# Rotary attention: lags of the softmax-transpose, value and output-copy stages and the step of the output projection

A Trainium2 kernel in raw Bass, reviewed for correctness before it was run.

## The reference

~~~python
import numpy as np
import jax
import jax.numpy as jnp
def _softmax(x, axis=-1):
    return jax.nn.softmax(x, axis=axis)
def _gelu(x):
    return jax.nn.gelu(x, approximate=True)
def _silu(x):
    return jax.nn.silu(x)
def _sigmoid(x):
    return jax.nn.sigmoid(x)
def _layernorm(x, axis=-1, eps=1e-05):
    m = jnp.mean(x, axis=axis, keepdims=True)
    v = jnp.var(x, axis=axis, keepdims=True)
    return (x - m) / jnp.sqrt(v + eps)
def _scatter_add(tgt, idx, src, axis=0):
    return tgt.at[idx].add(src)
def _segment_sum(src, seg, n):
    return jax.ops.segment_sum(src, seg, n)
kernel_name = 'mk_hybrid_d1_jaxref_r8_50ffb7'
def setup_inputs(seed: int=0):
    np.random.seed(seed)
    _w = jnp.asarray
    def _L0_attn_a_setup():
        import jax, jax.numpy as jnp
        import numpy as np
        import math
        NUM_BUCKETS = 32
        MAX_DISTANCE = 128
        HEADS = 16
        D_MODEL = 128
        def _relative_position_bucket(rel_pos, num_buckets=NUM_BUCKETS, max_distance=MAX_DISTANCE):
            n = jnp.maximum(-rel_pos, 0)
            max_exact = num_buckets // 2
            is_small = n < max_exact
            val_large = max_exact + (jnp.log(jnp.maximum(n, 1).astype(jnp.float32) / max_exact) / math.log(max_distance / max_exact) * (num_buckets - max_exact)).astype(jnp.int32)
            val_large = jnp.minimum(val_large, num_buckets - 1)
            return jnp.where(is_small, n, val_large)
        key = jax.random.key(seed)
        ks = jax.random.split(key, 7)
        d = D_MODEL
        s = 1.0 / math.sqrt(d)
        x = jax.random.normal(ks[0], (2, 256, d), dtype=jnp.float32)
        Wq = jax.random.normal(ks[1], (d, d), dtype=jnp.float32) * s
        Wk = jax.random.normal(ks[2], (d, d), dtype=jnp.float32) * s
        Wv = jax.random.normal(ks[3], (d, d), dtype=jnp.float32) * s
        Wo = jax.random.normal(ks[4], (d, d), dtype=jnp.float32) * s
        bo = jnp.zeros((d,), dtype=jnp.float32)
        rel_emb = jax.random.normal(ks[5], (NUM_BUCKETS, HEADS), dtype=jnp.float32) * 0.02
        return {'x': x, 'Wq': Wq, 'Wk': Wk, 'Wv': Wv, 'Wo': Wo, 'bo': bo, 'rel_emb': rel_emb}
    _L0_attn_a_in = _L0_attn_a_setup()
    def _L0_attn_b_setup():
        import jax, jax.numpy as jnp
        import numpy as np
        HEADS = 16
        DIM_HEAD = 64
        ROT_DIM = 32
        SCALE = DIM_HEAD ** (-0.5)
        def _rope(x):
            n = x.shape[2]
            inv_freq = 1.0 / 10000.0 ** (jnp.arange(0, ROT_DIM, 2, dtype=jnp.float32) / ROT_DIM)
            ang = jnp.arange(n, dtype=jnp.float32)[:, None] * inv_freq[None, :]
            cos, sin = (jnp.cos(ang), jnp.sin(ang))
            x_rot, x_pass = (x[..., :ROT_DIM], x[..., ROT_DIM:])
            x1 = x_rot[..., 0::2]
            x2 = x_rot[..., 1::2]
            y1 = x1 * cos - x2 * sin
            y2 = x2 * cos + x1 * sin
            y = jnp.stack([y1, y2], axis=-1).reshape(x_rot.shape)
            return jnp.concatenate([y, x_pass], axis=-1)
        key = jax.random.key(seed)
        ks = jax.random.split(key, 5)
        b, n, d = (4, 256, 128)
        inner = HEADS * DIM_HEAD
        return {'queries': jax.random.normal(ks[0], (b, n, d), jnp.float32), 'Wq': jax.random.normal(ks[1], (d, inner), jnp.float32) * d ** (-0.5), 'Wkv': jax.random.normal(ks[2], (d, 2 * inner), jnp.float32) * d ** (-0.5), 'Wout': jax.random.normal(ks[3], (inner, d), jnp.float32) * inner ** (-0.5), 'bout': jnp.zeros((d,), jnp.float32)}
    _L0_attn_b_in = _L0_attn_b_setup()
    def _L0_ffn_setup():
        import jax, jax.numpy as jnp
        import numpy as np
        B, S, D = (4, 512, 128)
        E, F_EXP = (16, 256)
        F_C = 2.0
        F_SH = 256
        key = jax.random.key(seed)
        ks = jax.random.split(key, 8)
        s = 0.02
        return {'hidden_states': jax.random.normal(ks[0], (B, S, D), jnp.float32), 'gate_w': jax.random.normal(ks[1], (E, D), jnp.float32) * s, 'Wg': jax.random.normal(ks[2], (E, F_EXP, D), jnp.float32) * s, 'Wu': jax.random.normal(ks[3], (E, F_EXP, D), jnp.float32) * s, 'Wd': jax.random.normal(ks[4], (E, D, F_EXP), jnp.float32) * s, 'Ws_g': jax.random.normal(ks[5], (F_SH, D), jnp.float32) * s, 'Ws_u': jax.random.normal(ks[6], (F_SH, D), jnp.float32) * s, 'Ws_d': jax.random.normal(ks[7], (D, F_SH), jnp.float32) * s}
    _L0_ffn_in = _L0_ffn_setup()
    _d = {'L0_attn_a_x': _L0_attn_a_in['x'], 'L0_attn_a_Wq': _L0_attn_a_in['Wq'], 'L0_attn_a_Wk': _L0_attn_a_in['Wk'], 'L0_attn_a_Wv': _L0_attn_a_in['Wv'], 'L0_attn_a_Wo': _L0_attn_a_in['Wo'], 'L0_attn_a_bo': _L0_attn_a_in['bo'], 'L0_attn_a_rel_emb': _L0_attn_a_in['rel_emb'], 'L0_attn_b_Wq': _L0_attn_b_in['Wq'], 'L0_attn_b_Wkv': _L0_attn_b_in['Wkv'], 'L0_attn_b_Wout': _L0_attn_b_in['Wout'], 'L0_attn_b_bout': _L0_attn_b_in['bout'], 'L0_ffn_gate_w': _L0_ffn_in['gate_w'], 'L0_ffn_Wg': _L0_ffn_in['Wg'], 'L0_ffn_Wu': _L0_ffn_in['Wu'], 'L0_ffn_Wd': _L0_ffn_in['Wd'], 'L0_ffn_Ws_g': _L0_ffn_in['Ws_g'], 'L0_ffn_Ws_u': _L0_ffn_in['Ws_u'], 'L0_ffn_Ws_d': _L0_ffn_in['Ws_d']}
    _x0 = _d['L0_attn_a_x']
    _d['L0_attn_a_x'] = jax.random.normal(jax.random.fold_in(jax.random.key(seed), 1), (16, 256, 128), dtype=_x0.dtype)
    del _x0
    return _d
def reference(L0_attn_a_x, L0_attn_a_Wq, L0_attn_a_Wk, L0_attn_a_Wv, L0_attn_a_Wo, L0_attn_a_bo, L0_attn_a_rel_emb, L0_attn_b_Wq, L0_attn_b_Wkv, L0_attn_b_Wout, L0_attn_b_bout, L0_ffn_gate_w, L0_ffn_Wg, L0_ffn_Wu, L0_ffn_Wd, L0_ffn_Ws_g, L0_ffn_Ws_u, L0_ffn_Ws_d):
    def _L0_attn_a_ref(x, Wq, Wk, Wv, Wo, bo, rel_emb):
        import jax, jax.numpy as jnp
        import numpy as np
        import math
        NUM_BUCKETS = 32
        MAX_DISTANCE = 128
        HEADS = 16
        D_MODEL = 128
        def _relative_position_bucket(rel_pos, num_buckets=NUM_BUCKETS, max_distance=MAX_DISTANCE):
            n = jnp.maximum(-rel_pos, 0)
            max_exact = num_buckets // 2
            is_small = n < max_exact
            val_large = max_exact + (jnp.log(jnp.maximum(n, 1).astype(jnp.float32) / max_exact) / math.log(max_distance / max_exact) * (num_buckets - max_exact)).astype(jnp.int32)
            val_large = jnp.minimum(val_large, num_buckets - 1)
            return jnp.where(is_small, n, val_large)
        b, n, d = x.shape
        h = HEADS
        dh = d // h
        scale = dh ** (-0.5)
        q = (x @ Wq).reshape(b, n, h, dh).transpose(0, 2, 1, 3)
        k = (x @ Wk).reshape(b, n, h, dh).transpose(0, 2, 1, 3)
        v = (x @ Wv).reshape(b, n, h, dh).transpose(0, 2, 1, 3)
        sim = jnp.einsum('bhid,bhjd->bhij', q, k) * scale
        pos = jnp.arange(n, dtype=jnp.int32)
        rel_pos = pos[None, :] - pos[:, None]
        buckets = _relative_position_bucket(rel_pos)
        bias = rel_emb[buckets]
        sim = sim + jnp.transpose(bias, (2, 0, 1))[None]
        mask_value = -jnp.finfo(sim.dtype).max
        causal_mask = jnp.triu(jnp.ones((n, n), dtype=bool), k=1)
        sim = jnp.where(causal_mask[None, None], mask_value, sim)
        attn = jax.nn.softmax(sim, axis=-1)
        out = jnp.einsum('bhij,bhjd->bhid', attn, v)
        out = out.transpose(0, 2, 1, 3).reshape(b, n, d)
        return out @ Wo + bo
    def _L0_attn_b_ref(queries, Wq, Wkv, Wout, bout):
        import jax, jax.numpy as jnp
        import numpy as np
        HEADS = 16
        DIM_HEAD = 64
        ROT_DIM = 32
        SCALE = DIM_HEAD ** (-0.5)
        def _rope(x):
            n = x.shape[2]
            inv_freq = 1.0 / 10000.0 ** (jnp.arange(0, ROT_DIM, 2, dtype=jnp.float32) / ROT_DIM)
            ang = jnp.arange(n, dtype=jnp.float32)[:, None] * inv_freq[None, :]
            cos, sin = (jnp.cos(ang), jnp.sin(ang))
            x_rot, x_pass = (x[..., :ROT_DIM], x[..., ROT_DIM:])
            x1 = x_rot[..., 0::2]
            x2 = x_rot[..., 1::2]
            y1 = x1 * cos - x2 * sin
            y2 = x2 * cos + x1 * sin
            y = jnp.stack([y1, y2], axis=-1).reshape(x_rot.shape)
            return jnp.concatenate([y, x_pass], axis=-1)
        b, n, _ = queries.shape
        q = queries @ Wq
        kv = queries @ Wkv
        k, v = jnp.split(kv, 2, axis=-1)
        split_heads = lambda t: t.reshape(b, n, HEADS, DIM_HEAD).transpose(0, 2, 1, 3)
        q, k, v = (split_heads(q), split_heads(k), split_heads(v))
        q, k = (_rope(q), _rope(k))
        sim = jnp.einsum('bhid,bhjd->bhij', q, k) * SCALE
        attn = jax.nn.softmax(sim, axis=-1)
        out = jnp.einsum('bhij,bhjd->bhid', attn, v)
        out = out.transpose(0, 2, 1, 3).reshape(b, n, HEADS * DIM_HEAD)
        return out @ Wout + bout
    def _L0_ffn_ref(hidden_states, gate_w, Wg, Wu, Wd, Ws_g, Ws_u, Ws_d):
        import jax, jax.numpy as jnp
        import numpy as np
        B, S, D = (4, 512, 128)
        E, F_EXP = (16, 256)
        F_C = 2.0
        F_SH = 256
        b, s, d = hidden_states.shape
        e = gate_w.shape[0]
        cap = int(s * F_C / e)
        logits = jnp.einsum('bsd,ed->bse', hidden_states, gate_w)
        scores = jax.nn.softmax(logits, axis=-1).transpose(0, 2, 1)
        topk_w, topk_idx = jax.lax.top_k(scores, cap)
        x_tok = jnp.take_along_axis(hidden_states[:, None, :, :], topk_idx[..., None], axis=2)
        g = jnp.einsum('becd,efd->becf', x_tok, Wg)
        u = jnp.einsum('becd,efd->becf', x_tok, Wu)
        h = jax.nn.gelu(g, approximate=False) * u
        eo = jnp.einsum('becf,edf->becd', h, Wd) * topk_w[..., None]
        offs = (jnp.arange(b) * s)[:, None, None]
        flat_idx = (topk_idx + offs).reshape(-1)
        flat = jnp.zeros((b * s, d), hidden_states.dtype)
        flat = flat.at[flat_idx].add(eo.reshape(-1, d))
        out = flat.reshape(b, s, d)
        gs = jnp.einsum('bsd,fd->bsf', hidden_states, Ws_g)
        us = jnp.einsum('bsd,fd->bsf', hidden_states, Ws_u)
        shared = jnp.einsum('bsf,df->bsd', jax.nn.gelu(gs, approximate=False) * us, Ws_d)
        return out + shared
    x = L0_attn_a_x
    x = x + _L0_attn_a_ref(_layernorm(x, axis=-1), L0_attn_a_Wq, L0_attn_a_Wk, L0_attn_a_Wv, L0_attn_a_Wo, L0_attn_a_bo, L0_attn_a_rel_emb)
    x = x + _L0_ffn_ref(_layernorm(x, axis=-1), L0_ffn_gate_w, L0_ffn_Wg, L0_ffn_Wu, L0_ffn_Wd, L0_ffn_Ws_g, L0_ffn_Ws_u, L0_ffn_Ws_d)
    x = x + _L0_attn_b_ref(_layernorm(x, axis=-1), L0_attn_b_Wq, L0_attn_b_Wkv, L0_attn_b_Wout, L0_attn_b_bout)
    x = x + _L0_ffn_ref(_layernorm(x, axis=-1), L0_ffn_gate_w, L0_ffn_Wg, L0_ffn_Wu, L0_ffn_Wd, L0_ffn_Ws_g, L0_ffn_Ws_u, L0_ffn_Ws_d)
    return x
_drawn_inputs = setup_inputs
def setup_inputs(seed=0):
    import zlib
    import numpy as np
    out = dict(_drawn_inputs(seed))
    spreads = {'L0_attn_a_bo': (0.0, 0.1), 'L0_attn_b_bout': (0.0, 0.1)}
    factors = {'L0_attn_a_rel_emb': 8.0,
     'L0_ffn_gate_w': 8.0,
     'L0_ffn_Wg': 8.0,
     'L0_ffn_Wu': 8.0,
     'L0_ffn_Wd': 8.0,
     'L0_ffn_Ws_g': 3.611,
     'L0_ffn_Ws_u': 3.548,
     'L0_ffn_Ws_d': 3.559}
    for name, (base, spread) in spreads.items():
        noise = np.random.default_rng([zlib.crc32(name.encode()), seed]).standard_normal(out[name].shape)
        drawn = base * np.exp(spread * noise) if base else spread * noise
        out[name] = jnp.asarray(drawn.astype(out[name].dtype))
    for name, factor in factors.items():
        out[name] = (out[name] * factor).astype(out[name].dtype)
    return out
~~~

## The kernel before

This version passed the check below.

Parts that the change does not touch are left out, as marked.

~~~python
import math
from contextlib import ExitStack, contextmanager
import numpy as np
import concourse.bass as bass
from concourse import mybir
F32 = mybir.dt.float32
F32R = mybir.dt.float32r
BF16 = mybir.dt.bfloat16
ALU = mybir.AluOpType
ACT = mybir.ActivationFunctionType
AX = mybir.AxisListType
NB = 16
N = 256
D = 128
NH = 2
NT = NB * NH
EPS = 1e-5
BIG = 1.0e38
@contextmanager
def semaphores(nc, tag, names):
    held = {n: nc.alloc_semaphore(tag + n) for n in names.split()}
    yield held
# ... lines 23 to 58 left out
def causal_attention(nc, ctx, x, ident, x_in, wq, wk, wv, wo, bo, rel_emb, buckets):
    H, DH = 16, 8
    GROUPS, GH = 4, 4
    SCALE = DH ** -0.5
    LT, LP, LN_ = 3, 6, 8
    PARTS = [(0, 2), (1, 1), (2, 0), (0, 1), (1, 0), (0, 0)]
    RUNS = [(5, 1), (3, 2), (0, 3)]
    place_of = lambda side, p: p if side == 0 else 2 - p
    KR = DH * len(PARTS)
    def sb(name, shape, dt=F32):
        return ctx.enter_context(nc.sbuf_tensor("a_" + name, shape, dt))
    def bank(name):
        return ctx.enter_context(nc.psum_tensor("a_" + name, [128, 512], F32))
# ... lines 72 to 93 left out
    parts = nc.dram_tensor("a_parts", (2, 2, 3, DH, H, N), BF16)
    SKEW = 8
    scratch = nc.dram_tensor("a_bias_by_distance", (SKEW, H, 384), F32)
    S, PT = [bank("S0"), bank("S1")], [bank("PT0"), bank("PT1")]
    OT, ON, QK, M = bank("OT"), bank("ON"), bank("QK"), bank("M")
# ... lines 99 to 103 left out
    N_EV_ACT = 4
    DRAIN = 14
    B_STEP, W_STEP = 10, 12
    X_STEP = 1
    LOOPS = (NB - 2) // 2
# ... lines 109 to 196 left out
    def _(pe):
# ... lines 198 to 248 left out
        TB = (0, 128, 256)
# ... lines 250 to 283 left out
        def iteration(b, par, attend, prep):
            for step in range(H if attend else DRAIN):
                if attend:
                    scores(b, par, step)
                n, h = lagged(b, step, LT)
                if real(n) and (attend or step < LT):
                    transpose_p(n, h)
                n, h = lagged(b, step, LP)
                if h % 4 == 3 and real(n) and (attend or step < LP):
                    attend_v(n, par if step >= LP else 1 - par, h // 4)
                n, h = lagged(b, step, LN_)
                if h % 4 == 3 and real(n) and (attend or step < LN_):
# ... lines 296 to 308 left out
    def _(act):
# ... lines 310 to 352 left out
        def iteration(b, par, attend, prep):
            for step in range(H if attend else DRAIN):
                if step == X_STEP + 4 and prep:
                    prep_d(b + 1)
                n, h = lagged(b, step, LT)
                if ev_act(h) and real(n) and (attend or step < LT):
                    copy_p(n, h)
                if attend:
                    exps(b, step)
                n, h = lagged(b, step, LP)
                if h % 4 == 3 and real(n) and (attend or step < LP):
                    copy_o(n, h // 4)
                if prep:
# ... lines 366 to 376 left out
    def _(dve):
# ... lines 378 to 455 left out
        def iteration(b, par, attend, prep):
            for step in range(H if attend else DRAIN):
                if attend:
                    add_bias(b, step)
                if step == X_STEP + 3 and prep:
                    prep_c(b + 1)
                n, h = lagged(b, step, LT)
                if not ev_act(h) and real(n) and (attend or step < LT):
                    copy_p(n, h)
                n, h = lagged(b, step, LN_)
# ... lines 466 to 489 left out
def expert_choice_ffn(nc, tag, x, ident, gate_w, wg, wu, wd, ws_g, ws_u, ws_d, slots):
    E, F, CAP = 16, 256, 32
    FT = F // 128
    EC = E * CAP
    JE = 128 // CAP
    NJ = E // JE
    BG = 128 // E
    NG = NB // BG
    with ExitStack() as ctx:
        def sb(name, shape, dt=F32):
            return ctx.enter_context(nc.sbuf_tensor(tag + name, shape, dt))
# ... lines 501 to 510 left out
        with ExitStack() as mid:
            eo_all = mid.enter_context(nc.sbuf_tensor(tag + "eo_all", [128, NB, NJ, D], F32))
            eo = [mid.enter_context(nc.sbuf_tensor(tag + f"eo{u}", [128, NB * CAP // 128, D], F32)) for u in range(2)]
            moved = mid.enter_context(semaphores(nc, tag, "moved0 moved1"))
            with ExitStack() as sub:
                xg_hi = sub.enter_context(nc.sbuf_tensor(tag + "xg_hi", [128, E, NB, CAP], F32R))
                xg_lo = sub.enter_context(nc.sbuf_tensor(tag + "xg_lo", [128, E, NB, CAP], F32R))
# ... lines 518 to 524 left out
def normalise_and_share(nc, tag, ctx, x, ident, gate_w, ws_g, ws_u, ws_d, slots, logits, xn_all, slot, E, F, FT, CAP):
    sb = lambda name, shape, dt=F32: ctx.enter_context(nc.sbuf_tensor(tag + name, shape, dt))
    bank = lambda name: ctx.enter_context(nc.psum_tensor(tag + name, [128, 512], F32))
    C = 2 * F + E
# ... lines 529 to 537 left out
    XT, G, U = ([bank(n + str(u)) for u in range(2)] for n in ("XT", "G", "U"))
    L, Y = bank("L"), bank("Y")
# ... lines 540 to 542 left out
    DEPTH, LEAD = 5, 6
# ... lines 544 to 661 left out
def route(nc, tag, ctx, ident, logits, weight, place, E, CAP, BG, NG):
    sb = lambda name, shape, dt=F32: ctx.enter_context(nc.sbuf_tensor(tag + name, shape, dt))
# ... lines 664 to 668 left out
    W = [ctx.enter_context(nc.psum_tensor(tag + f"W{g}", [128, 512], F32)) for g in range(NG)]
    P = [ctx.enter_context(nc.psum_tensor(tag + f"P{g}", [128, 512], F32)) for g in range(NG)]
# ... lines 671 to 732 left out
class ExpertWeights:
    SETS, SPLITS = 4, 2
    EARLY = 2
    def __init__(self, nc, tag, ctx, wg, wu, wd, F, FT):
        sb = lambda name, shape, dt=F32: ctx.enter_context(nc.sbuf_tensor(tag + name, shape, dt))
# ... lines 738 to 755 left out
def gather(nc, tag, ctx, xn_all, place, slot, xg_hi, xg_lo, weights, E, CAP):
    sb = lambda name, shape, dt=F32: ctx.enter_context(nc.sbuf_tensor(tag + name, shape, dt))
    bank = lambda name: ctx.enter_context(nc.psum_tensor(tag + name, [128, 512], F32))
# ... lines 759 to 761 left out
    XH, XL = ([bank(n + str(u)) for u in range(2)] for n in ("XH", "XL"))
    s = ctx.enter_context(semaphores(nc, tag, "hi lo hot got outh outl"))
    blk = ctx.enter_context(nc.Block())
    DEPTH, LEAD = 2, 4
# ... lines 766 to 824 left out
def experts(nc, tag, ctx, xg_hi, xg_lo, weights, eo, eo_all, moved, E, F, FT, CAP):
    S = NB * CAP
    ST = S // 128
    UNROLL = 4
    sb = lambda name, shape, dt=F32: ctx.enter_context(nc.sbuf_tensor(tag + name, shape, dt))
    bank = lambda name: ctx.enter_context(nc.psum_tensor(tag + name, [128, 512], F32))
    w_hi, w_lo, w_down = weights.w_hi, weights.w_lo, weights.w_down
    act_g = sb("act_g", [128, FT, S])
    hid = [sb(f"hid{u}", [128, FT, S]) for u in range(2)]
    G, U, Y = ([bank(n + str(t)) for t in range(2)] for n in ("G", "U", "Y"))
    s = ctx.enter_context(semaphores(nc, tag, "gu gel hid y eo"))
    blk = ctx.enter_context(nc.Block())
    def turns(eng, iteration):
        for e in range(UNROLL):
            iteration(e, e, 0)
        with eng.Fori(1, E // UNROLL) as i:
            for u in range(UNROLL):
                iteration(UNROLL * i + u, u, i)
        iteration(E, 0, E // UNROLL)
    def half_count(e, u, i):
        return (UNROLL // 2) * i + u // 2 + 1
    @blk.sync
    def _(sp):
        def load(e, u, i):
            a, c = values(sp, e, e - 3)
            need(sp, weights.s["w_lo"], c)
            weights.load_gates(sp, a, u)
            need(sp, s["y"], c)
            weights.load_down(sp, a, u)
        def iteration(e, u, i):
            if not (isinstance(e, int) and e + 2 >= E):
                load(e + 2, (u + 2) % UNROLL, i + (u + 2) // UNROLL)
            if not (isinstance(e, int) and e == 0):
                v, = values(sp, e)
                sp.wait_ge(s["eo"], v)
                move_rows(sp, eo, eo_all, moved, CAP, (u - 1) % UNROLL, i - 1 if u == 0 else i)
        for e in range(UNROLL):
            iteration(e, e, 0)
        with sp.Fori(1, E // UNROLL - 1) as i:
            for u in range(UNROLL):
                iteration(UNROLL * i + u, u, i)
        for e in range(E - UNROLL, E):
            iteration(e, e % UNROLL, E // UNROLL - 1)
    @blk.scalar
    def _(act):
        def iteration(e, u, i):
            if within(e, E) and not (isinstance(e, int) and e < weights.EARLY):
                act.wait_ge(s["gu"], FT * (e - 1))
                weights.split_high(act, u, i)
            e, u = e - 1, (u - 1) % UNROLL
            if within(e, E):
                for t in range(FT):
                    act.wait_ge(s["gu"], FT * e + t + 1)
                    need(act, s["hid"], FT * (e - 1) + t + 1)
                    nc.scalar.activation(act_g[:, t, :], G[t][:, :], ACT.Gelu).then_inc(s["gel"], 1)
        turns(act, iteration)
    @blk.gpsimd
    def _(pool):
        def iteration(e, u, i):
            if within(e, E) and not (isinstance(e, int) and e < weights.EARLY):
                weights.split_low(pool, e, u)
        turns(pool, iteration)
    @blk.vector
    def _(dve):
        def down(e, u, i):
            dve.wait_ge(s["y"], e + 1)
            n = half_count(e, u, i)
            need(dve, moved[f"moved{u % 2}"], 64 * (n - 1))
            nc.vector.tensor_copy(eo[u % 2][:, :, :], Y[u % 2][:, :].rearrange("p (t d) -> p t d", t=ST)).then_inc(s["eo"], 1)
        def iteration(e, u, i):
            if not (isinstance(e, int) and e == 0):
                e1, u1 = e - 1, (u - 1) % UNROLL
                for t in range(FT):
                    dve.wait_ge(s["gel"], FT * e1 + t + 1)
                    need(dve, s["y"], e1 - 1)
                    nc.vector.tensor_tensor(hid[u1 % 2][:, t, :], act_g[:, t, :], U[t][:, :], ALU.mult).then_inc(s["hid"], 1)
            if not (isinstance(e, int) and e < 2):
                u2 = (u - 2) % UNROLL
                down(e - 2, u2, i - 1 if u < 2 else i)
        turns(dve, iteration)
        down(E - 1, UNROLL - 1, E // UNROLL - 1)
    @blk.tensor
    def _(pe):
        def down(e, u, i):
            pe.wait_ge(s["hid"], FT * (e + 1))
            pe.wait_ge(weights.s[f"wd{u}"], 16 * (i + 1))
            need(pe, s["eo"], e - 1)
            for st in range(ST):
                for t in range(FT):
                    last = nc.tensor.matmul(Y[u % 2][:, D * st:D * st + D], hid[u % 2][:, t, 128 * st:128 * st + 128],
                                            w_down[u][:, t, :], start=(t == 0), stop=(t == FT - 1))
            last.then_inc(s["y"], 1)
        def iteration(e, u, i):
            if within(e, E):
                pe.wait_ge(weights.s["w_lo"], e + 1)
                hi = xg_hi[:, bass.ds(e, 1), :, :].rearrange("p a b c -> p (a b c)")
                lo = xg_lo[:, bass.ds(e, 1), :, :].rearrange("p a b c -> p (a b c)")
                for t in range(FT):
                    need(pe, s["hid"], FT * (e - 1) + t + 1)
                    for k, bank_ in enumerate((G[t], U[t])):
                        cols = slice(128 * t, 128 * t + 128)
                        nc.tensor.matmul(bank_[:, :], w_hi[u % 2][:, k, cols], hi, start=True, stop=False)
                        nc.tensor.matmul(bank_[:, :], w_hi[u % 2][:, k, cols], lo, start=False, stop=False)
                        last = nc.tensor.matmul(bank_[:, :], w_lo[u % 2][:, k, cols], hi, start=False, stop=True)
                    last.then_inc(s["gu"], 1)
            if not (isinstance(e, int) and e == 0):
                down(e - 1, (u - 1) % UNROLL, i - 1 if u == 0 else i)
        turns(pe, iteration)
def combine(nc, tag, ctx, x, ident, place, weight, slot, eo, eo_all, moved, E, CAP, NJ):
    sb = lambda name, shape, dt=F32: ctx.enter_context(nc.sbuf_tensor(tag + name, shape, dt))
    bank = lambda name: ctx.enter_context(nc.psum_tensor(tag + name, [128, 512], F32))
    hot = [sb(f"hot{u}", [128, NH, E, CAP]) for u in range(2)]
    mix = [sb(f"mix{u}", [128, NH, E, CAP]) for u in range(2)]
    mix_t = [sb(f"mix_t{u}", [128, NJ, N]) for u in range(2)]
    T = [[bank(f"T{u}{k}") for k in range(2)] for u in range(2)]
    Y = [bank(f"Y{u}") for u in range(2)]
    s = ctx.enter_context(semaphores(nc, tag, "hot mix t0 t1 ta tv y xadd"))
    blk = ctx.enter_context(nc.Block())
    DEPTH, LEAD = 4, 6
    @blk.sync
    def _(sp):
        move_rows(sp, eo, eo_all, moved, CAP, (E - 1) % 4, (E - 1) // 4)
    @blk.gpsimd
    def _(pool):
        def iteration(it, par):
            if within(it, NB):
                pool.wait_ge(s["hot"], it + 1)
                need(pool, s["t1"], it - 1)
                w = weight[:, :, bass.ds(it, 1), :].rearrange("p t a e -> p t e a").broadcast_to([128, NH, E, CAP])
                nc.gpsimd.tensor_tensor(mix[par][:, :, :, :], hot[par][:, :, :, :], w, ALU.mult).then_inc(s["mix"], 1)
        pipelined(pool, iteration, NB, DEPTH, LEAD)
    @blk.vector
    def _(dve):
        def iteration(it, par):
            if within(it, NB):
                need(dve, s["mix"], it - 1)
                for half in range(NH):
                    last = is_in_slot(nc, hot[par][:, half, :, :], place, slot, half, it, E, CAP)
                last.then_inc(s["hot"], 1)
            b = it - 2
            if within(b, NB):
                dve.wait_ge(s["t1"], b + 1)
                need(dve, s["y"], b - 1)
                nc.vector.tensor_copy(mix_t[par][:, 2:4, :], T[par][1][:, :].rearrange("p (j s) -> p j s", j=2)).then_inc(s["tv"], 1)
            b = it - 4
            if within(b, NB):
                dve.wait_ge(s["y"], b + 1)
                nc.vector.tensor_tensor(x[:, bass.ds(2 * b, NH), :], x[:, bass.ds(2 * b, NH), :],
                                        Y[par][:, 0:N].rearrange("p (t d) -> p t d", t=NH), ALU.add).then_inc(s["xadd"], 1)
        pipelined(dve, iteration, NB, DEPTH, LEAD)
    @blk.scalar
    def _(act):
        def iteration(it, par):
            b = it - 2
            if within(b, NB):
                act.wait_ge(s["t0"], b + 1)
                need(act, s["y"], b - 1)
                nc.scalar.copy(mix_t[par][:, 0:2, :], T[par][0][:, :].rearrange("p (j s) -> p j s", j=2)).then_inc(s["ta"], 1)
        pipelined(act, iteration, NB, DEPTH, LEAD)
    @blk.tensor
    def _(pe):
        def iteration(it, par):
            b = it - 1
            if within(b, NB):
                pe.wait_ge(s["mix"], b + 1)
                for k, (freed, signal) in enumerate((("ta", "t0"), ("tv", "t1"))):
                    need(pe, s[freed], b - 1)
                    for j in range(2 * k, 2 * k + 2):
                        for half in range(NH):
                            at = N * (j % 2) + 128 * half
                            last = nc.tensor.transpose(
                                T[1 - par][k][:, at:at + 128],
                                mix[1 - par][:, half, 4 * j:4 * j + 4, :].rearrange("p e c -> p (e c)"), ident[:, :])
                    last.then_inc(s[signal], 1)
            b = it - 3
            if isinstance(b, int) and b == 0:
                for u in range(2):
                    pe.wait_ge(moved[f"moved{u}"], 64 * E // 2)
            if within(b, NB):
                pe.wait_ge(s["ta"], b + 1)
                pe.wait_ge(s["tv"], b + 1)
                need(pe, s["xadd"], b - 1)
                for half in range(NH):
                    for j in range(NJ):
                        rows = eo_all[:, bass.ds(b, 1), j, :].rearrange("p a d -> p (a d)")
                        last = nc.tensor.matmul(Y[1 - par][:, D * half:D * half + D],
                                                mix_t[1 - par][:, j, 128 * half:128 * half + 128], rows,
                                                start=(j == 0), stop=(j == NJ - 1))
                last.then_inc(s["y"], 1)
        pipelined(pe, iteration, NB, DEPTH, LEAD)
def rotary_attention(nc, ctx, x, ident, wqk, wv, wout, bout, cos, sin):
    H, DH = 16, 64
    PAIRS = H // 2
    W = 2 * N
    LI, LS, LT, LP, LO = 1, 2, 3, 6, 7
    def sb(name, shape, dt=F32):
        return ctx.enter_context(nc.sbuf_tensor("b_" + name, shape, dt))
    def bank(name):
        return ctx.enter_context(nc.psum_tensor("b_" + name, [128, 512], F32))
    CW = 3 * H * DH
    VC = 2 * H * DH
    FIRST = 512
    W_PARTS = (slice(0, FIRST), slice(FIRST, VC), slice(VC, CW))
    w_in, w_hi, w_lo = sb("w_in", [128, CW]), sb("w_hi", [128, CW], F32R), sb("w_lo", [128, CW], F32R)
    w_out = sb("w_out", [128, PAIRS, D])
    b_all = sb("b_all", [128, D])
    turn_c, turn_s = sb("turn_c", [128, W]), sb("turn_s", [128, W])
    stat, mv, rstd = sb("stat", [128, NH, 6]), sb("mv", [128, NH, 2]), sb("rstd", [128, 2, NH])
    gate, consts = sb("gate", [128, 1]), sb("consts", [128, 2])
    xn = sb("xn", [128, NH, D])
    xt_hi, xt_lo = sb("xt_hi", [128, N], F32R), sb("xt_lo", [128, N], F32R)
    swapped = [sb(f"swapped{u}", [128, W]) for u in range(2)]
    scaled = [sb(f"scaled{u}", [128, W]) for u in range(2)]
    turned = sb("turned", [128, W])
    qk = [sb(f"qk{u}", [128, W]) for u in range(2)]
    qk_hi, qk_lo = sb("qk_hi", [128, PAIRS, W], F32R), sb("qk_lo", [128, PAIRS, W], F32R)
    v = [sb(f"v{u}", [128, NH, H * DH]) for u in range(2)]
    prob = [sb(f"prob{n}", [128, 2, N]) for n in range(8)]
    prob_t = [sb(f"prob_t{n}", [128, 2, N]) for n in range(4)]
    shift, total, r_sum = sb("shift", [128, 4, 2]), sb("total", [128, 4, 2]), sb("r_sum", [128, 4, 2])
    o_t = sb("o_t", [128, PAIRS, N])
    S, PT = [bank("S0"), bank("S1")], [bank("PT0"), bank("PT1")]
    OT, QK, VY = [bank("OT0"), bank("OT1")], bank("QK"), bank("VY")
    names = ("w0_loaded w1_loaded w2_loaded c_loaded hi split ready prep mv veps rstd xn xb xt xth xtl qkp sw tu qk qh ql vp vs "
             "sc mx ex tr pt rc sc_even sc_odd ot o y xadd")
    s = ctx.enter_context(semaphores(nc, "b_", names))
    LOOPS = (NB - 2) // 2
    DRAIN = 10
    def stepper(eng, iteration):
        iteration(0, 0, True, True)
        with eng.Fori(0, LOOPS) as i:
            for u in range(2):
                iteration(2 * i + 1 + u, (1 + u) % 2, True, True)
        iteration(NB - 1, (NB - 1) % 2, True, False)
        iteration(NB, NB % 2, False, False)
    def lagged(b, step, lag):
        return (b, step - lag) if step >= lag else (b - 1, step - lag + H)
    def due(b, step, lag, attend):
        n, h = lagged(b, step, lag)
        return (n, h) if (not isinstance(n, int) or n >= 0) and (attend or step < lag) else None
    def projected(b, step, lag, prep):
        at = step - lag
        if at % 2 == 0:
            return None
        if at < 5:
            return (b, PAIRS - 2 + at // 2) if within(b, NB) else None
        return (b + 1, at // 2 - 2) if prep else None
    LR, LH = 1, 3
    X_STEP = 4
    V_STEPS = (10, 12, 14, 15)
    Y_STEP = 8
    blk = ctx.enter_context(nc.Block())
    @blk.sync
    def _(sp):
        sp.dma_start(w_in[:, 0:FIRST], wqk[:, 0:FIRST]).then_inc(s["w0_loaded"], 16)
        sp.dma_start(w_in[:, FIRST:VC], wqk[:, FIRST:VC]).then_inc(s["w1_loaded"], 16)
        sp.dma_start(w_in[:, VC:CW], wv).then_inc(s["w2_loaded"], 16)
        sp.dma_start(turn_c[:, :], cos).then_inc(s["c_loaded"], 16)
        sp.dma_start(turn_s[:, :], sin).then_inc(s["c_loaded"], 16)
        sp.dma_start(w_out[:, :, :], wout.rearrange("(t p) d -> p t d", p=128)).then_inc(s["c_loaded"], 16)
        sp.dma_start(b_all[:, :], bout.rearrange("(a d) -> a d", a=1).broadcast_to([128, D])).then_inc(s["c_loaded"], 16)
    @blk.gpsimd
    def _(pool):
        nc.gpsimd.memset(consts[:, 0:1], EPS)
        nc.gpsimd.memset(consts[:, 1:2], -0.5).then_inc(s["ready"], 1)
        pool.wait_ge(s["ready"], 1)
        def prep_r(b):
            pool.wait_ge(s["mv"], b + 1)
            rstd_tiles(nc, pool, mv, consts, rstd, s["veps"], b + 1).then_inc(s["rstd"], 1)
        def prep_x(b):
            pool.wait_ge(s["xn"], b + 1)
            nc.gpsimd.tensor_tensor(x[:, bass.ds(2 * b, 2), :], x[:, bass.ds(2 * b, 2), :],
                                    b_all[:, :].rearrange("p (a d) -> p a d", a=1).broadcast_to([128, NH, D]),
                                    ALU.add).then_inc(s["xb"], 1)
        def rotate(b, p):
            pool.wait_ge(s["sw"], PAIRS * b + p + 1)
            need(pool, s["qk"], PAIRS * b + p)
            nc.gpsimd.tensor_tensor(turned[:, :], swapped[p % 2][:, :], turn_s[:, :], ALU.mult).then_inc(s["tu"], 1)
            pool.wait_ge(s["tu"], PAIRS * b + p + 1)
            need(pool, s["ql"], PAIRS * b + p - 1)
            nc.gpsimd.tensor_tensor(qk[p % 2][:, :], scaled[p % 2][:, :], turned[:, :], ALU.add).then_inc(s["qk"], 1)
        def scale(b, h):
            pool.wait_ge(s["rc"], H * b + h + 1)
            r = r_sum[:, h % 4, :].rearrange("p (t a) -> p t a", a=1).broadcast_to([128, NH, N])
            nc.gpsimd.tensor_tensor(prob[h % 8][:, :, :], prob[h % 8][:, :, :], r, ALU.mult).then_inc(s["sc_even"], 2)
        prep_r(0)
        pool.wait_ge(s["c_loaded"], 64)
        prep_x(0)
        for p in range(PAIRS - 3):
            rotate(0, p)
        def iteration(b, par, attend, prep):
            for step in range(H if attend else DRAIN):
                if (nh := due(b, step, LS, attend)) is not None and nh[1] % 2 == 0:
                    scale(*nh)
                if (pq := projected(b, step, LR, prep)) is not None:
                    rotate(*pq)
                if prep and step == 0:
                    prep_r(b + 1)
                if prep and step == 2:
                    prep_x(b + 1)
        stepper(pool, iteration)
    @blk.tensor
    def _(pe):
        def transpose_x(b):
            pe.wait_ge(s["xn"], b + 1)
            need(pe, s["sw"], PAIRS * b)
            for half in range(NH):
                last = nc.tensor.transpose(QK[:, 128 * half:128 * half + 128], xn[:, half, :], ident[:, :])
            last.then_inc(s["xt"], 1)
        def project(b, p, bank=QK, banks=1):
            pe.wait_ge(s["xtl"], b + 1)
            need(pe, s["sw"], PAIRS * b + p + 1 - banks)
            for k in range(2):
                out, cols = bank[:, N * k:N * k + N], slice(128 * (2 * p + k), 128 * (2 * p + k) + 128)
                nc.tensor.matmul(out, w_hi[:, cols], xt_hi[:, :], start=True, stop=False)
                nc.tensor.matmul(out, w_hi[:, cols], xt_lo[:, :], start=False, stop=False)
                last = nc.tensor.matmul(out, w_lo[:, cols], xt_hi[:, :], start=False, stop=True)
            last.then_inc(s["qkp"], 1)
        def project_v(b, c):
            pe.wait_ge(s["xtl"], b + 1)
            need(pe, s["vs"], 4 * b + c)
            if c == 0:
                need(pe, s["xadd"], b - 1)
            rows = slice(128 * (c // 2), 128 * (c // 2) + 128)
            cols = slice(VC + 512 * (c % 2), VC + 512 * (c % 2) + 512)
            nc.tensor.matmul(VY[:, :], xt_hi[:, rows], w_hi[:, cols], start=True, stop=False)
            nc.tensor.matmul(VY[:, :], xt_lo[:, rows], w_hi[:, cols], start=False, stop=False)
            nc.tensor.matmul(VY[:, :], xt_hi[:, rows], w_lo[:, cols], start=False, stop=True).then_inc(s["vp"], 1)
        def scores(b, h):
            pe.wait_ge(s["ql"], PAIRS * b + h // 2 + 1)
            need(pe, s["ex"], H * b + h - 1)
            rows = slice(DH * (h % 2), DH * (h % 2) + DH)
            for t in range(NH):
                out, q, k = S[h % 2][:, N * t:N * t + N], slice(128 * t, 128 * t + 128), slice(N, W)
                nc.tensor.matmul(out, qk_hi[rows, h // 2, q], qk_hi[rows, h // 2, k], start=True, stop=False)
                nc.tensor.matmul(out, qk_hi[rows, h // 2, q], qk_lo[rows, h // 2, k], start=False, stop=False)
                last = nc.tensor.matmul(out, qk_lo[rows, h // 2, q], qk_hi[rows, h // 2, k], start=False, stop=True)
            last.then_inc(s["sc"], 1)
        def transpose_p(b, h):
            pe.wait_ge(s[("sc_even", "sc_odd")[h % 2]], H * b + h + 2 - h % 2)
            need(pe, s["pt"], H * b + h - 1)
            for t in range(NH):
                for kt in range(NH):
                    last = nc.tensor.transpose(PT[h % 2][:, N * kt + 128 * t:N * kt + 128 * t + 128],
                                               prob[h % 8][:, t, 128 * kt:128 * kt + 128], ident[:, :])
            last.then_inc(s["tr"], 1)
        def attend_v(b, par, p):
            pe.wait_ge(s["pt"], H * b + 2 * p + 2)
            if p == 0:
                pe.wait_ge(s["vs"], 4 * (b + 1))
            need(pe, s["o"], PAIRS * b + p - 1)
            for kt in range(NH):
                for g in range(2):
                    h = 2 * p + g
                    last = nc.tensor.matmul(OT[p % 2][DH * g:DH * g + DH, 0:N], v[par][:, kt, DH * h:DH * h + DH],
                                            prob_t[h % 4][:, kt, :], start=(kt == 0), stop=(kt == NH - 1))
            last.then_inc(s["ot"], 1)
        def project_out(b):
            pe.wait_ge(s["o"], PAIRS * (b + 1))
            pe.wait_ge(s["vs"], 4 * min(b + 2, NB) if isinstance(b, int) else 4 * (b + 2))
            for half in range(NH):
                for p in range(PAIRS):
                    last = nc.tensor.matmul(VY[:, D * half:D * half + D], o_t[:, p, 128 * half:128 * half + 128],
                                            w_out[:, p, :], start=(p == 0), stop=(p == PAIRS - 1))
            last.then_inc(s["y"], 1)
        transpose_x(0)
        for p in range(PAIRS - 2):
            if p in (0, 2):
                pe.wait_ge(s["split"], 1 + p // 2)
            project(0, p, (QK, OT[1])[p % 2], 2)
            if p == 1:
                pe.wait_ge(s["split"], 3)
            if 1 <= p < 5:
                project_v(0, p - 1)
        pe.wait_ge(s["c_loaded"], 64)
        def iteration(b, par, attend, prep):
            for step in range(H if attend else DRAIN):
                if attend:
                    scores(b, step)
                if (nh := due(b, step, LT, attend)) is not None:
                    transpose_p(*nh)
                if (nh := due(b, step, LP, attend)) is not None and nh[1] % 2:
                    attend_v(nh[0], par if step >= LP else 1 - par, nh[1] // 2)
                if step == Y_STEP and not (isinstance(b, int) and b == 0):
                    project_out(b - 1)
                if step == X_STEP and prep:
                    transpose_x(b + 1)
                if (pq := projected(b, step, 0, prep)) is not None:
                    project(*pq)
                if step in V_STEPS and prep:
                    project_v(b + 1, V_STEPS.index(step))
        stepper(pe, iteration)
    @blk.scalar
    def _(act):
        def split_w(part):
            cols = W_PARTS[part]
            act.wait_ge(s[f"w{part}_loaded"], 16)
            nc.scalar.copy(w_hi[:, cols], w_in[:, cols]).then_inc(s["hi"], 1)
        split_w(0)
        def prep_t(b):
            act.wait_ge(s["xt"], b + 1)
            need(act, s["qkp"], PAIRS * b)
            need(act, s["vp"], 4 * b)
            nc.scalar.copy(xt_hi[:, :], QK[:, 0:N]).then_inc(s["xth"], 1)
        def copy_v(b, par, c):
            act.wait_ge(s["vp"], 4 * b + c + 1)
            need(act, s["ot"], PAIRS * (b - 1))
            nc.scalar.copy(v[par][:, c // 2, 512 * (c % 2):512 * (c % 2) + 512], VY[:, :]).then_inc(s["vs"], 1)
        def exps(b, h):
            act.wait_ge(s["mx"], H * b + h + 1)
            need(act, s["tr"], H * b + h - 7)
            for t in range(NH):
                last = nc.scalar.activation(prob[h % 8][:, t, :], S[h % 2][:, N * t:N * t + N], ACT.Exp,
                                            bias=shift[:, h % 4, t:t + 1], accum_out=total[:, h % 4, t:t + 1])
            last.then_inc(s["ex"], 1)
        def copy_p(b, h):
            act.wait_ge(s["tr"], H * b + h + 1)
            need(act, s["ot"], PAIRS * b + h // 2 - 1)
            nc.scalar.copy(prob_t[h % 4][:, :, :], PT[h % 2][:, :].rearrange("p (k q) -> p k q", k=NH)).then_inc(s["pt"], 1)
        def split_hi(b, p):
            act.wait_ge(s["qk"], PAIRS * b + p + 1)
            need(act, s["sc"], H * (b - 1) + 2 * p + 2)
            nc.scalar.copy(qk_hi[:, p, :], qk[p % 2][:, :]).then_inc(s["qh"], 1)
        prep_t(0)
        split_w(1)
        split_w(2)
        for p in range(4):
            split_hi(0, p)
            copy_v(0, 0, p)
        def iteration(b, par, attend, prep):
            for step in range(H if attend else DRAIN):
                if step == X_STEP + 1 and prep:
                    prep_t(b + 1)
                if (pq := projected(b, step, LH, prep)) is not None:
                    split_hi(*pq)
                if attend:
                    exps(b, step)
                if (nh := due(b, step, LT, attend)) is not None:
                    copy_p(*nh)
                if step in V_STEPS and prep:
                    copy_v(b + 1, 1 - par, V_STEPS.index(step))
        stepper(act, iteration)
    @blk.vector
    def _(dve):
# ... lines 1269 to 1326 left out
        def iteration(b, par, attend, prep):
            for step in range(H if attend else DRAIN):
                if attend:
                    greatest(b, step)
                if step == Y_STEP + 1 and not (isinstance(b, int) and b == 0):
                    dve.wait_ge(s["y"], b)
                    dve.wait_ge(s["xb"], b)
# ... lines 1334 to 1338 left out
                if (pq := projected(b, step, LR, prep)) is not None:
                    rotate(*pq, OT[1] if isinstance(b, int) and b == 0 and step == 0 else QK)
                if (nh := due(b, step, LI, attend)) is not None:
                    inverse(*nh)
                if (nh := due(b, step, LS, attend)) is not None and nh[1] % 2:
                    scale(*nh)
                if (nh := due(b, step, LO, attend)) is not None and nh[1] % 2:
                    copy_o(nh[0], nh[1] // 2)
                if (pq := projected(b, step, LH, prep)) is not None:
# ... lines 1348 to 1364 left out
def load_constants(nc, x, x_in, ident, ident_in, with_x):
    with nc.semaphore("ident_loaded") as loaded, nc.Block() as blk:
# ... lines 1367 to 1372 left out
def store(nc, x, out):
    with nc.semaphore("stored") as stored, nc.Block() as blk:
# ... lines 1375 to 1378 left out
def build(nc, t, out, parts=("a", "f1", "b", "f2")):
    with ExitStack() as top:
        x = top.enter_context(nc.sbuf_tensor("tokens", [128, NT, D], F32))
        ident = top.enter_context(nc.sbuf_tensor("identity", [128, 128], F32))
# ... lines 1383 to 1419 left out
def kernel(**inputs):
# ... lines 1421 to 1424 left out
    tensors = {n: nc.dram_tensor(n, a.shape, mybir.dt.from_np(a.dtype), kind="ExternalInput").ap()
               for n, a in arrays.items()}
    out = nc.dram_tensor("out", (NB, N, D), F32, kind="ExternalOutput").ap()
# ... lines 1428 to 1430 left out
~~~

## The change

The change gives the software pipeline of the rotary attention more slack. Probability transposes run four steps behind the scores instead of three, the value matmuls seven instead of six, and the copies out of the output banks nine instead of seven. The output projection moves from step 8 to step 9, so that it still follows the last output copy of the previous batch. With the longer distances the tensor engine should wait less for the softmax scaling and the vector engine less for the value matmuls.

~~~diff
--- before.py
+++ after.py
@@ -1015,9 +1015,9 @@
 def rotary_attention(nc, ctx, x, ident, wqk, wv, wout, bout, cos, sin):
     H, DH = 16, 64
     PAIRS = H // 2
     W = 2 * N
-    LI, LS, LT, LP, LO = 1, 2, 3, 6, 7
+    LI, LS, LT, LP, LO = 1, 2, 4, 7, 9
     def sb(name, shape, dt=F32):
         return ctx.enter_context(nc.sbuf_tensor("b_" + name, shape, dt))
     def bank(name):
         return ctx.enter_context(nc.psum_tensor("b_" + name, [128, 512], F32))
@@ -1071,9 +1071,9 @@
         return (b + 1, at // 2 - 2) if prep else None
     LR, LH = 1, 3
     X_STEP = 4
     V_STEPS = (10, 12, 14, 15)
-    Y_STEP = 8
+    Y_STEP = 9
     blk = ctx.enter_context(nc.Block())
     @blk.sync
     def _(sp):
         sp.dma_start(w_in[:, 0:FIRST], wqk[:, 0:FIRST]).then_inc(s["w0_loaded"], 16)
~~~

## The check

The check is the build for the chip, then a run in the instruction-level simulator with its race detector on. The run must end, and the outputs must be finite and agree with the reference within bounds. The ways it can end:

A. it passes
B. a data race: two accesses to the same memory (SBUF, PSUM or DRAM) that nothing orders, a PSUM bank conflict among them
C. a semaphore race: a wait that different increments can meet, or an increment or clear that is not ordered with a wait and can change what the wait sees
D. deadlock or hang: instructions wait on each other for ever, whether the build finds the cycle, the simulator stops, or the run times out
E. NaN or inf turns up in an output or on the way
F. wrong values: finite, but they differ from the reference by more than the check allows
G. a read of memory that was never written or still holds another tile's data, or an access out of bounds
H. the build refuses the kernel: no space, an operand or instruction that the hardware rules do not allow, or a check of the builder such as low-precision accumulation
I. the chip stops the program with an error

## The review, before the run

**Drain trip, counted per engine.** `stepper` ends with `iteration(NB, NB % 2, False, False)`, which runs `range(H if attend else DRAIN)`. `DRAIN = 10` is unchanged, so only steps 0 to 9 exist.
- LT=4: steps 0–3 handle heads 12–15 of batch 15. Complete.
- LP=7: odd heads 9–15 at steps 0, 2, 4, 6. Complete.
- LO=9: odd heads 7–15 at steps 0, 2, 4, 6, 8. Head 15, pair 7, lands on step 8. Complete.
- PE `if step == Y_STEP`: step 9, the last step that exists. `project_out(15)` is issued and `y` reaches 16.
- DVE `if step == Y_STEP + 1`: step 10. **That step does not exist in the drain.** With the old `Y_STEP = 8` it was step 9 and ran.

The guarded DVE body waits with `dve.wait_ge(s["y"], b)` and `dve.wait_ge(s["xb"], b)`. Its remaining lines are left out, but it is evidently the residual add that reads `VY` and raises `xadd`. For b = 16 it is never issued. Batch 15 keeps `x` plus the bias from `prep_x`, without its attention output. Earlier batches are added at step 10 of the next full 16-step trip, so batches 0–14 are right.

The only visible waiter on `xadd` is `project_v` through `need(pe, s["xadd"], b - 1)`, whose calls inside the trips run only under `prep`. Nothing visible waits for the sixteenth count. The program should end.

**Size of the error.** One batch of sixteen lacks the whole attention term before the second FFN, whose layernorm, router logits and top-32 selection also move. By estimate the term is about 0.1 per element, finite, and far above the rounding that the hi/lo splits protect.

**Steady-state order.**
- `VY`: `project_v(b+1, 0)` on PE at step 10 needs the DVE add of step 10. On DVE only `greatest(b, 10)` precedes it in that step, and PE issues `scores(b, 10)` before `project_v`. No cycle.
- `o_t`: pair 7 of b−1 is copied at step 8, `project_out(b-1)` runs at step 9 behind `pe.wait_ge(s["o"], PAIRS * (b + 1))`, and the DVE wait on `y` at step 10 precedes `copy_o(b, 0)` in the same step. Safe.
- `OT`: `attend_v(p)` at step 2p+8 needs `copy_o(p-2)` at step 2p+6. Safe.
- `prob_t`: for even heads `copy_p(h)` and the `attend_v` that frees its slot fall on the same step, as before, because LP−LT is still 3; for odd heads that `attend_v` falls one step earlier. `attend_v` does not need that copy. Safe.
- `prob`: `exps(h)` needs the transpose of h−8, at step h−4. Eight buffers suffice.
- `PT`: `transpose_p(h)` at step h+4 needs `copy_p(h-2)` at step h+2. Safe.
- `v`: `copy_v(b+1)` from step 10 needs all of batch b−1's `ot`, whose last is at step 6. Safe.
- `VY` in the drain: the wait on `o` = 128 also covers the add of batch 14, which is earlier in DVE order. Safe.

**Doubtful order.** `r_sum` has four slots. At LT=3, `transpose_p(h-4)` preceded `scores(h)` on PE, so the `ex` count for head h implied that Pool's `scale(h-4)` had finished. At LT=4 that transpose follows `scores(h)`. If no wait of DVE ahead of `inverse(h)` (its own on `sc_even` or `tr`, or one that `greatest(b, h + 1)` brings) covers Pool's `scale(h-4)`, DVE could overwrite a slot Pool still reads. Pool's `rotate` calls may cover this elsewhere, but not in the late steps of batch 15's trip. The style of explicit `need` calls makes a guard likely.

**Shapes, dtypes, allocation.** Unchanged. No new reads of unwritten memory.

Least trust: the DVE step `Y_STEP + 1` against `DRAIN = 10`.

A 4%, B 14%, C 2%, D 3%, E 1%, F 74%, G 1%, H 1%, I 0%

Forecast: F

## The result

The version gave wrong values.

~~~text
output 0 (16, 256, 128): relative error 2.435e-02 (under 2e-2 is asked for); farthest at (15, 29, 84): -1.127162218093872 for 4.667763710021973
~~~

## The repair

A later version passed the same check. Against the failing version:

~~~diff
--- before.py
+++ after.py
@@ -1010,19 +1010,19 @@
                         last = nc.tensor.matmul(Y[1 - par][:, D * half:D * half + D],
                                                 mix_t[1 - par][:, j, 128 * half:128 * half + 128], rows,
                                                 start=(j == 0), stop=(j == NJ - 1))
                 last.then_inc(s["y"], 1)
         pipelined(pe, iteration, NB, DEPTH, LEAD)
 def rotary_attention(nc, ctx, x, ident, wqk, wv, wout, bout, cos, sin):
     H, DH = 16, 64
     PAIRS = H // 2
     W = 2 * N
-    LI, LS, LT, LP, LO = 1, 2, 4, 7, 9
+    LI, LS, LT, LP, LO = 1, 2, 4, 6, 7
     def sb(name, shape, dt=F32):
         return ctx.enter_context(nc.sbuf_tensor("b_" + name, shape, dt))
     def bank(name):
         return ctx.enter_context(nc.psum_tensor("b_" + name, [128, 512], F32))
     CW = 3 * H * DH
     VC = 2 * H * DH
     FIRST = 512
     W_PARTS = (slice(0, FIRST), slice(FIRST, VC), slice(VC, CW))
     w_in, w_hi, w_lo = sb("w_in", [128, CW]), sb("w_hi", [128, CW], F32R), sb("w_lo", [128, CW], F32R)
@@ -1063,22 +1063,22 @@
         n, h = lagged(b, step, lag)
         return (n, h) if (not isinstance(n, int) or n >= 0) and (attend or step < lag) else None
     def projected(b, step, lag, prep):
         at = step - lag
         if at % 2 == 0:
             return None
         if at < 5:
             return (b, PAIRS - 2 + at // 2) if within(b, NB) else None
         return (b + 1, at // 2 - 2) if prep else None
-    LR, LH = 1, 3
+    LR, LH = 1, 4
     X_STEP = 4
     V_STEPS = (10, 12, 14, 15)
-    Y_STEP = 9
+    Y_STEP = 8
     blk = ctx.enter_context(nc.Block())
     @blk.sync
     def _(sp):
         sp.dma_start(w_in[:, 0:FIRST], wqk[:, 0:FIRST]).then_inc(s["w0_loaded"], 16)
         sp.dma_start(w_in[:, FIRST:VC], wqk[:, FIRST:VC]).then_inc(s["w1_loaded"], 16)
         sp.dma_start(w_in[:, VC:CW], wv).then_inc(s["w2_loaded"], 16)
         sp.dma_start(turn_c[:, :], cos).then_inc(s["c_loaded"], 16)
         sp.dma_start(turn_s[:, :], sin).then_inc(s["c_loaded"], 16)
         sp.dma_start(w_out[:, :, :], wout.rearrange("(t p) d -> p t d", p=128)).then_inc(s["c_loaded"], 16)
~~~

## Which parts matter

Each of these was run through the same check:

- only the part of the repair at lines 1019 to 1019 (from `LI, LS, LT, LP, LO = 1, 2, 4, 7, 9`) of the failing version: gave wrong values, as before
- only the part of the repair at lines 1072 to 1075 (from `LR, LH = 1, 3`) of the failing version: passed the check

## Why

**The fault.** `rotary_attention` spreads the work of one batch over several trips. In trip b, from trip 1 on, the tensor engine runs `if step == Y_STEP`, which issues `project_out(b - 1)`. The vector engine runs `if step == Y_STEP + 1`, whose first lines are `dve.wait_ge(s["y"], b)` and `dve.wait_ge(s["xb"], b)`. The rest of that body is left out. From its waits and place it must be the residual add of batch b−1 from `VY`.

`stepper` issues trip 0, then 14 trips in the `Fori` (`LOOPS = (NB - 2) // 2` = 7, two per pass), then trip 15, and last `iteration(NB, NB % 2, False, False)`. That last trip has `attend` false, so it takes `range(H if attend else DRAIN)` with `DRAIN = 10`, which is steps 0 to 9.

- Before the change, `Y_STEP = 8`: the projection ran at step 8 and the add at step 9, the last step of the drain.
- After it, `Y_STEP = 9`: the projection runs at step 9 and the add belongs to step 10, which the drain does not have.

Trips 1 to 15 have 16 steps and add batches 0 to 14. Trip 16 alone would add batch 15, and no instruction is emitted for it. `project_out(15)` fills `VY`, but its result never reaches `x`.

No visible instruction waits for the missing `xadd`: the visible waiter is in `project_v`, whose calls inside the trips need `prep`. So the run ends without a hang, and nothing unwritten is read.

The message fits: "farthest at (15, 29, 84)" lies in the last batch. Batch 15 enters the second FFN without its attention term.

**The repair.** The second part of the repair, run alone, passed. It sets `Y_STEP = 8` and `LR, LH = 1, 4`. By the code, `Y_STEP = 8` is the cure, because it puts the add back on step 9, where it is emitted.

`LH` cannot restore the add. It only sets when `projected` yields work, and in trip 16 it yields none: `prep` is false and `within(b, NB)` should fail for b = 16. `Y_STEP = 8` without the `LH` change was not run. The value of `Y_STEP` changes the instructions emitted, so this is a cure and not a silenced check.

The passing run kept `LI, LS, LT, LP, LO = 1, 2, 4, 7, 9`. The longer lags are therefore not at fault. With `LO` = 9 the last output copy falls on step 8, the step of the projection, and the wait on `o` in `project_out` orders the two. The first part of the repair, run alone, left `Y_STEP` at 9 and gave wrong values as before. Its shorter `LP` and `LO` have nothing to do with the fault.

Raising `DRAIN` to 11 with `Y_STEP = 9` should also emit the add (not run).

**Not settled.** The add's own lines are not shown. No figures per batch are printed, so it is not shown directly that batches 0 to 14 were right. The farthest element is off by about 5.8, much more than a small missing term. A changed router choice in the second FFN could explain that, but no run shows it.

## On a chip

The chip would give the same kind of wrong result: the residual add for the last batch is never emitted, so no timing or hardware rule can bring it back. This rests on the code, namely `range(H if attend else DRAIN)` against `Y_STEP + 1`; no skill page is needed and no chip run is shown.

## The review in hindsight

The review named the fault and the right letter. The deciding step was to list each stage's steps in the drain trip against `DRAIN = 10`, engine by engine, and not to stop at the tensor engine's `if step == Y_STEP`, which still fits. The partner on the vector engine, `if step == Y_STEP + 1`, gave "step 10. **That step does not exist in the drain.**"

It also checked that nothing visible waits for the lost `xadd`, which separates wrong values from a hang.

Its doubt about the four slots of `r_sum` at `LT` = 4 was left open, because the lines of `inverse` are left out. The passing run with `LT` = 4 and the race detector on reported no race there.

The error estimate of "about 0.1 per element" concerned the missing term. It was not carried through to the check's measure. The margin proved thin, 2.435e-02 against 2e-2, so "far above the rounding" was not the comparison that decided the outcome.

## What to carry to other kernels

When a lag or step constant of a hand-made pipeline moves, list the last step of every stage on every engine and compare it with the length of the drain trip, offsets such as `Y_STEP + 1` included. A stage that falls past the end of an unrolled `range` is silently not emitted, and if nothing waits for its semaphore the program can still end. Here, by the code, the loss strikes the last batch, and the relative error over the whole output exceeded its bound only slightly; the index of the farthest element pointed to the place.
